# First full version of a pre-norm attention and ternary-FFN layer, with hand-written engine queues and semaphores

A Trainium2 kernel in raw Bass, reviewed for correctness before it was run.

## The reference

~~~python
import numpy as np
import jax
import jax.numpy as jnp
def _softmax(x, axis=-1):
    return jax.nn.softmax(x, axis=axis)
def _gelu(x):
    return jax.nn.gelu(x, approximate=True)
def _silu(x):
    return jax.nn.silu(x)
def _sigmoid(x):
    return jax.nn.sigmoid(x)
def _layernorm(x, axis=-1, eps=1e-05):
    m = jnp.mean(x, axis=axis, keepdims=True)
    v = jnp.var(x, axis=axis, keepdims=True)
    return (x - m) / jnp.sqrt(v + eps)
def _scatter_add(tgt, idx, src, axis=0):
    return tgt.at[idx].add(src)
def _segment_sum(src, seg, n):
    return jax.ops.segment_sum(src, seg, n)
kernel_name = 'mk_seq_preln_d1_jaxref_r8_a942a0'
def setup_inputs(seed: int=0):
    np.random.seed(seed)
    _w = jnp.asarray
    def _L0_attn_setup():
        import jax, jax.numpy as jnp
        import numpy as np
        HEAD_SIZE = 64
        key = jax.random.key(seed)
        ks = jax.random.split(key, 5)
        B, N, D, H, E, O = (2, 256, 128, 16, HEAD_SIZE, 128)
        return {'query': jax.random.normal(ks[0], (B, N, D), dtype=jnp.float32), 'Wq': jax.random.normal(ks[1], (H, D, E), dtype=jnp.float32) / np.sqrt(D), 'Wk': jax.random.normal(ks[2], (H, D, E), dtype=jnp.float32) / np.sqrt(D), 'Wv': jax.random.normal(ks[3], (H, D, E), dtype=jnp.float32) / np.sqrt(D), 'Wp': jax.random.normal(ks[4], (H * E, O), dtype=jnp.float32) / np.sqrt(H * E), 'bp': jnp.zeros((O,), dtype=jnp.float32)}
    _L0_attn_in = _L0_attn_setup()
    def _L0_ffn_setup():
        import jax, jax.numpy as jnp
        import numpy as np
        LN_EPS = 1e-05
        def layer_norm(x, g, b):
            mu = jnp.mean(x, axis=-1, keepdims=True)
            var = jnp.mean(jnp.square(x - mu), axis=-1, keepdims=True)
            return (x - mu) * jax.lax.rsqrt(var + LN_EPS) * g + b
        def ternary_quant(w):
            scale = 1.0 / jnp.clip(jnp.mean(jnp.abs(w)), 1e-05)
            wq = jnp.clip(jnp.round(w * scale), -1.0, 1.0) / scale
            return w + jax.lax.stop_gradient(wq - w)
        key = jax.random.key(seed)
        ks = jax.random.split(key, 3)
        dim, hidden = (128, 512)
        B, S = (8, 128)
        x = jax.random.normal(ks[0], (B, S, dim), dtype=jnp.float32)
        w1 = jax.random.normal(ks[1], (hidden, dim), dtype=jnp.float32) * 0.02
        w2 = jax.random.normal(ks[2], (dim, hidden), dtype=jnp.float32) * 0.02
        return {'x': x, 'ln1_g': jnp.ones((dim,), jnp.float32), 'ln1_b': jnp.zeros((dim,), jnp.float32), 'w1': w1, 'b1': jnp.zeros((hidden,), jnp.float32), 'ln2_g': jnp.ones((hidden,), jnp.float32), 'ln2_b': jnp.zeros((hidden,), jnp.float32), 'w2': w2, 'b2': jnp.zeros((dim,), jnp.float32)}
    _L0_ffn_in = _L0_ffn_setup()
    _d = {'L0_attn_query': _L0_attn_in['query'], 'L0_attn_Wq': _L0_attn_in['Wq'], 'L0_attn_Wk': _L0_attn_in['Wk'], 'L0_attn_Wv': _L0_attn_in['Wv'], 'L0_attn_Wp': _L0_attn_in['Wp'], 'L0_attn_bp': _L0_attn_in['bp'], 'L0_ffn_ln1_g': _L0_ffn_in['ln1_g'], 'L0_ffn_ln1_b': _L0_ffn_in['ln1_b'], 'L0_ffn_w1': _L0_ffn_in['w1'], 'L0_ffn_b1': _L0_ffn_in['b1'], 'L0_ffn_ln2_g': _L0_ffn_in['ln2_g'], 'L0_ffn_ln2_b': _L0_ffn_in['ln2_b'], 'L0_ffn_w2': _L0_ffn_in['w2'], 'L0_ffn_b2': _L0_ffn_in['b2']}
    _x0 = _d['L0_attn_query']
    _d['L0_attn_query'] = jax.random.normal(jax.random.fold_in(jax.random.key(seed), 1), (32, 256, 128), dtype=_x0.dtype)
    del _x0
    return _d
def reference(L0_attn_query, L0_attn_Wq, L0_attn_Wk, L0_attn_Wv, L0_attn_Wp, L0_attn_bp, L0_ffn_ln1_g, L0_ffn_ln1_b, L0_ffn_w1, L0_ffn_b1, L0_ffn_ln2_g, L0_ffn_ln2_b, L0_ffn_w2, L0_ffn_b2):
    def _L0_attn_ref(query, Wq, Wk, Wv, Wp, bp):
        import jax, jax.numpy as jnp
        import numpy as np
        HEAD_SIZE = 64
        B, N, D = query.shape
        H, _, E = Wq.shape
        scale = 1.0 / jnp.sqrt(jnp.asarray(E, query.dtype))
        q = jnp.einsum('bnd,hde->bhne', query, Wq) * scale
        k = jnp.einsum('bmd,hde->bhme', query, Wk)
        v = jnp.einsum('bmd,hde->bhme', query, Wv)
        logits = jnp.einsum('bhne,bhme->bhnm', q, k)
        attn = jax.nn.softmax(logits, axis=-1)
        out = jnp.einsum('bhnm,bhme->bnhe', attn, v)
        out = jnp.swapaxes(out, -1, -2).reshape(B, N, E * H)
        return jnp.dot(out, Wp) + bp
    def _L0_ffn_ref(x, ln1_g, ln1_b, w1, b1, ln2_g, ln2_b, w2, b2):
        import jax, jax.numpy as jnp
        import numpy as np
        LN_EPS = 1e-05
        def layer_norm(x, g, b):
            mu = jnp.mean(x, axis=-1, keepdims=True)
            var = jnp.mean(jnp.square(x - mu), axis=-1, keepdims=True)
            return (x - mu) * jax.lax.rsqrt(var + LN_EPS) * g + b
        def ternary_quant(w):
            scale = 1.0 / jnp.clip(jnp.mean(jnp.abs(w)), 1e-05)
            wq = jnp.clip(jnp.round(w * scale), -1.0, 1.0) / scale
            return w + jax.lax.stop_gradient(wq - w)
        h = layer_norm(x, ln1_g, ln1_b)
        h = jnp.einsum('bsd,hd->bsh', h, ternary_quant(w1)) + b1
        h = jax.nn.gelu(h, approximate=False)
        h = layer_norm(h, ln2_g, ln2_b)
        out = jnp.einsum('bsh,dh->bsd', h, ternary_quant(w2)) + b2
        return out
    x = L0_attn_query
    x = x + _L0_attn_ref(_layernorm(x, axis=-1), L0_attn_Wq, L0_attn_Wk, L0_attn_Wv, L0_attn_Wp, L0_attn_bp)
    x = x + _L0_ffn_ref(_layernorm(x, axis=-1), L0_ffn_ln1_g, L0_ffn_ln1_b, L0_ffn_w1, L0_ffn_b1, L0_ffn_ln2_g, L0_ffn_ln2_b, L0_ffn_w2, L0_ffn_b2)
    return x
_drawn_inputs = setup_inputs
def setup_inputs(seed=0):
    import zlib
    import numpy as np
    out = dict(_drawn_inputs(seed))
    spreads = {'L0_attn_bp': (0.0, 0.1),
     'L0_ffn_ln1_g': (1.0, 0.2),
     'L0_ffn_ln1_b': (0.0, 0.312),
     'L0_ffn_b1': (0.0, 0.1),
     'L0_ffn_ln2_g': (1.0, 0.2),
     'L0_ffn_ln2_b': (0.0, 0.294),
     'L0_ffn_b2': (0.0, 0.1)}
    factors = {}
    for name, (base, spread) in spreads.items():
        noise = np.random.default_rng([zlib.crc32(name.encode()), seed]).standard_normal(out[name].shape)
        drawn = base * np.exp(spread * noise) if base else spread * noise
        out[name] = jnp.asarray(drawn.astype(out[name].dtype))
    for name, factor in factors.items():
        out[name] = (out[name] * factor).astype(out[name].dtype)
    return out
~~~

## The kernel

A first version; none has passed the check yet.

The kernel keeps the whole activation tensor `X` in SBUF. It runs 32 batches of 16-head attention as a software pipeline over five hand-ordered engine queues, then runs the ternary feed-forward block over 64 token tiles. Query and key weights are folded into one matrix per head, and the zero mean of a normalised row frees feature 127 to carry the softmax shift. Each fp32 operand of the large matmuls is split into a high and a low fp16 part, and three of the four products are kept, except in the max matmuls, which use only the high parts. Setup temporaries are released and their space is reused by the feed-forward buffers.

~~~python
from contextlib import ExitStack
import concourse.bass as bass
import numpy as np
from concourse import mybir
F32, F16, BF16 = mybir.dt.float32, mybir.dt.float16, mybir.dt.bfloat16
ALU, ACT, AX = mybir.AluOpType, mybir.ActivationFunctionType, mybir.AxisListType
ROP = bass.bass_isa.ReduceOp
B, N, D = 32, 256, 128
H, E = 16, 64
F = 512
P = 128
NB = N // P
NT = B * NB
HC = H * E // P
FC = F // P
NH = B * H
EPS = 1e-5
TINY = 1e-20
VW = 130
GH = 4
Q_LEAD, MAX_LEAD, PV_LAG = 22, 19, 3
P_RING = 4
XT_RING = 3
class Signal:
    def __init__(self, sem, step=1):
        self.sem, self.step, self.count, self.at = sem, step, 0, {}
class Queues:
    def __init__(self):
        self.of = {name: [] for name in ("sp", "act", "pool", "dve", "pe")}
        self.waited = {}
    def do(self, engine, fn, signal=None, key=None):
        if signal is None:
            self.of[engine].append(fn)
            return
        signal.count += signal.step
        signal.at[key] = signal.count
        self.of[engine].append(lambda e: fn(e).then_inc(signal.sem, signal.step))
    def wait(self, engine, signal, key):
        value = signal.at[key]
        if self.waited.get((engine, signal.sem), 0) >= value:
            return
        self.waited[engine, signal.sem] = value
        self.of[engine].append(lambda e: e.wait_ge(signal.sem, value))
    def replay(self, engine, e):
        for fn in self.of[engine]:
            fn(e)
def layer(nc, x_in, wq_in, wk_in, wv_in, wp_in, bp_in, g1_in, lb1_in, w1_in, b1_in,
          g2_in, lb2_in, w2_in, b2_in, out):
    ctx = ExitStack()
    with ctx:
        def sb(name, shape, dt=F32):
            return ctx.enter_context(nc.sbuf_tensor(name, shape, dt))
        def signal(name, step=1):
            return Signal(ctx.enter_context(nc.semaphore(name)), step)
        q = Queues()
        do, wait = q.do, q.wait
        bank = [ctx.enter_context(nc.psum_tensor(f"bank{i}", [P, 512], F32)) for i in range(8)]
        X = sb("X", [P, NT, D])
        ident = sb("ident", [P, P])
        Mh, Ml = sb("Mh", [P, H, D], F16), sb("Ml", [P, H, D], F16)
        Wvh, Wvl = sb("Wvh", [P, H * E], F16), sb("Wvl", [P, H * E], F16)
        Wph, Wpl = sb("Wph", [P, HC, D], F16), sb("Wpl", [P, HC, D], F16)
        T1h, T1l = sb("T1h", [P, F], F16), sb("T1l", [P, F], F16)
        T2h, T2l = sb("T2h", [P, FC, D], F16), sb("T2l", [P, FC, D], F16)
        bias_rows = sb("bias_rows", [P, F], BF16)
        ones_bf = sb("ones_bf", [P, P], BF16)
        bias2 = sb("bias2", [P, D])
        bp_all = sb("bp_all", [P, D])
        largest = sb("largest", [P, 20])
        s_exp = sb("s_exp", [P, H])
        s_y, s_f1, s_f2 = sb("s_y", [P, 1]), sb("s_f1", [P, 1]), sb("s_f2", [P, 1])
        half = sb("half", [P, 2])
        xn = sb("xn", [P, NB, D])
        xTh = [sb(f"xTh{i}", [P, N], F16) for i in range(XT_RING)]
        xTl = [sb(f"xTl{i}", [P, N], F16) for i in range(XT_RING)]
        Qh = [sb(f"Qh{i}", [P, H, N], F16) for i in range(2)]
        Ql = [sb(f"Ql{i}", [P, H, N], F16) for i in range(2)]
        negmax = [sb(f"negmax{i}", [P, P]) for i in range(2)]
        shift = [sb(f"shift{i}", [H * NB, P], F16) for i in range(2)]
        V = [sb(f"V{i}", [P, NB, H, VW], F16) for i in range(2)]
        p32 = [sb(f"p32_{i}", [P, NB, N]) for i in range(P_RING)]
        ph = [sb(f"ph{i}", [P, NB, N], F16) for i in range(P_RING)]
        pl = [sb(f"pl{i}", [P, NB, N], F16) for i in range(P_RING)]
        o_part = [sb(f"o_part{i}", [P, NB, E]) for i in range(2)]
        O = [sb(f"O{i}", [P, NB, H, E]) for i in range(2)]
        rsum = [sb(f"rsum{i}", [P, NB, H]) for i in range(2)]
        OTh, OTl = sb("OTh", [P, HC, N], F16), sb("OTl", [P, HC, N], F16)
        st0, mv0 = sb("st0", [P, NB, 6]), sb("mv0", [P, NB, 2])
        ve0, r0 = sb("ve0", [P, NB]), sb("r0", [P, NB])
        st1, mv1 = sb("st1", [P, NB, 6]), sb("mv1", [P, NT, 2])
        ve1, r1 = sb("ve1", [P, NT]), sb("r1", [P, NT])
        setup = ExitStack()
        def tmp(name, shape, dt=F32):
            return setup.enter_context(nc.sbuf_tensor(name, shape, dt))
        W = tmp("W", [P, 3, H * E])
        Wlast = tmp("Wlast", [P, 3, H * E])
        WT = O[1][:, :, :, :].rearrange("p t h e -> p (t h e)").rearrange("p (i c d) -> p i c d", i=2, c=HC)
        M32 = O[0][:, :, :, :].rearrange("p t h e -> p (t h e)").rearrange("p (h d) -> p h d", h=H)
        Wp = tmp("Wp", [P, HC, D])
        w1, w2 = tmp("w1", [P, FC, D]), tmp("w2", [P, F])
        g1, lb1, g2, lb2 = tmp("g1", [P, 1]), tmp("lb1", [P, 1]), tmp("g2", [P, FC]), tmp("lb2", [P, FC])
        b1_all = tmp("b1_all", [P, F])
        b2_all = tmp("b2_all", [P, D])
        ones = tmp("ones", [P, P])
        part = tmp("part", [P, 20])
        psums, sums = tmp("psums", [P, 2]), tmp("sums", [P, 2])
        inv = tmp("inv", [P, 20])
        clip, sc, rsc = tmp("clip", [P, 2]), tmp("sc", [P, 2]), tmp("rsc", [P, 2])
        gs1, gs2 = tmp("gs1", [P, 1]), tmp("gs2", [P, FC])
        inv_f1 = tmp("inv_f1", [P, 1])
        wT32 = [Wlast[:, 0, 0:F], Wlast[:, 0, F:2 * F]]
        above = [Wlast[:, 1, 0:F], Wlast[:, 1, F:2 * F]]
        below = [Wlast[:, 2, 0:F], Wlast[:, 2, F:2 * F]]
        tern = [tmp("tern1", [P, F]), tmp("tern2", [P, F])]
        lbrep1, lbrep2 = tmp("lbrep1", [P, P]), tmp("lbrep2", [P, FC, P])
        bn = b1_all
        bpart = [tmp(f"bpart{i}", [P, F], BF16) for i in range(3)]
        s_wl = [signal(f"s_load_{n}", 16) for n in ("w", "last", "wp", "ffn", "rows")]
        s_xl = [signal(f"s_load_x{i}", 16) for i in range(9)]
        w_loaded, last_loaded, wp_loaded, ffn_loaded, rows_loaded = s_wl
        x_of = {}
        edges = [0, 2] + list(range(4, B + 1, 4))
        edges = sorted(set(edges))
        x_tok = x_in.rearrange("b (t p) d -> p (b t) d", p=P)
        def load(dst, src, sig, key, **kw):
            do("sp", lambda e: e.dma_start(dst, src, **kw), sig, key)
        for i, src in enumerate((wq_in, wk_in)):
            load(W[:, i, :].rearrange("p (h e) -> p h e", h=H), src.rearrange("h d e -> d h e"), w_loaded, "w")
        load(W[:, 2, :].rearrange("p (h e) -> p h e", h=H), wv_in.rearrange("h d e -> d h e"), w_loaded, "w")
        for i, src in enumerate((wq_in, wk_in, wv_in)):
            load(Wlast[:, i, :].rearrange("p (h e) -> p h e", h=H),
                 src[:, D - 1, :].partition_broadcast(P), last_loaded, "last")
        def load_x(c):
            a, z = edges[c], edges[c + 1]
            load(X[:, NB * a:NB * z, :], x_tok[:, NB * a:NB * z, :], s_xl[c], "x")
            for b in range(a, z):
                x_of[b] = s_xl[c]
        load_x(0)
        wp_v = wp_in.rearrange("(e c hh) o -> hh e c o", c=HC, hh=2)
        for hh in range(2):
            load(Wp[hh * E:(hh + 1) * E, :, :], wp_v[hh], wp_loaded, "wp")
        load(bp_all[:, :], bp_in.partition_broadcast(P), rows_loaded, "rows")
        load(w1[:, :, :], w1_in.rearrange("(c p) d -> p c d", p=P), ffn_loaded, "ffn")
        load(w2[:, :], w2_in, ffn_loaded, "ffn")
        load(g1[:, :], g1_in.rearrange("(p o) -> p o", o=1), ffn_loaded, "ffn")
        load(lb1[:, :], lb1_in.rearrange("(p o) -> p o", o=1), ffn_loaded, "ffn")
        load(g2[:, :], g2_in.rearrange("(c p) -> p c", p=P), ffn_loaded, "ffn", allow_slow_non_contiguous=True)
        load(lb2[:, :], lb2_in.rearrange("(c p) -> p c", p=P), ffn_loaded, "ffn", allow_slow_non_contiguous=True)
        load(b1_all[:, :], b1_in.partition_broadcast(P), rows_loaded, "rows")
        load(b2_all[:, :], b2_in.partition_broadcast(P), rows_loaded, "rows")
        for c in range(1, len(edges) - 1):
            load_x(c)
        s_const, s_id = signal("s_const"), signal("s_ident")
        do("pool", lambda e: e.memset(ident[:, :], 0.0), s_id, "zero")
        do("pool", lambda e: e.memset(half[:, :], -0.5), s_const, "half")
        wait("pool", s_id, "zero")
        do("pool", lambda e: e.affine_select(out=ident[:, :], in_=ident[:, :], compare_op=ALU.not_equal, fill=1.0,
                                             base=0, pattern=[[-1, P]], channel_multiplier=1), s_id, "ident")
        s_dc = signal("s_dve_const")
        for i in range(2):
            do("dve", lambda e, i=i: e.memset(negmax[i][:, :], 0.0))
            do("dve", lambda e, i=i: e.memset(V[i][:, :, :, 2 * E:2 * E + 1], 1.0))
        do("dve", lambda e: e.memset(xn[:, :, D - 1:D], 1.0))
        do("dve", lambda e: e.memset(ones[:, :], 1.0))
        do("dve", lambda e: e.memset(ones_bf[:, :], 1.0))
        do("dve", lambda e: e.memset(bias_rows[:, :], 0.0), s_dc, "consts")
        s_w = signal("s_weights")
        wait("dve", w_loaded, "w")
        wait("dve", last_loaded, "last")
        for i in range(3):
            do("dve", lambda e, i=i: e.tensor_tensor(W[:, i, :], W[:, i, :], Wlast[:, i, :], ALU.subtract), s_w, f"w{i}")
        s_wt, s_wtc, s_m, s_mc = signal("s_wt"), signal("s_wt_copied"), signal("s_m"), signal("s_m_copied")
        wait("pe", s_id, "ident")
        for i in range(2):
            wait("pe", s_w, f"w{i}")
            for k in range(2):
                ps = bank[2 * i + k]
                for c in range(4):
                    cc = 4 * k + c
                    do("pe", lambda e, ps=ps, c=c, cc=cc, i=i: e.transpose(
                        ps[:, c * P:(c + 1) * P], W[:, i, cc * P:(cc + 1) * P], ident[:, :]),
                        *((s_wt, (i, k)) if c == 3 else ()))
                wait("act", s_wt, (i, k))
                do("act", lambda e, ps=ps, i=i, k=k: e.activation(
                    WT[:, i, 4 * k:4 * k + 4, :], ps[:, :].rearrange("p (c d) -> p c d", c=4), ACT.Copy), s_wtc, (i, k))
        for k in range(4):
            ps, odd, c0 = bank[4 + k], k % 2, 4 * (k // 2)
            rows = slice(odd * E, (odd + 1) * E)
            wait("pe", s_wtc, (1, k // 2))
            for j in range(4):
                do("pe", lambda e, ps=ps, j=j, c0=c0, rows=rows: e.matmul(
                    ps[:, j * D:(j + 1) * D], WT[rows, 0, c0 + j, :], WT[rows, 1, c0 + j, :], start=True, stop=True),
                    *((s_m, k) if j == 3 else ()))
            wait("act", s_m, k)
            do("act", lambda e, ps=ps, odd=odd, c0=c0: e.activation(
                M32[:, :, :].rearrange("p (c hh) d -> p c hh d", hh=2)[:, c0:c0 + 4, odd, :],
                ps[:, :].rearrange("p (c d) -> p c d", c=4), ACT.Copy), s_mc, k)
        s_ft, s_fc = signal("s_ffn_t"), signal("s_ffn_copied")
        wait("pe", ffn_loaded, "ffn")
        for i in range(2):
            wait("pe", s_wtc, (0, i))
            for c in range(FC):
                src = w1[:, c, :] if i == 0 else w2[:, c * P:(c + 1) * P]
                do("pe", lambda e, i=i, c=c, src=src: e.transpose(bank[i][:, c * P:(c + 1) * P], src, ident[:, :]),
                   *((s_ft, i) if c == FC - 1 else ()))
            wait("act", s_ft, i)
            wait("act", s_w, "w2")
            do("act", lambda e, i=i: e.activation(wT32[i], bank[i][:, :], ACT.Copy), s_fc, i)
        def red(dst, src, op=ALU.max, axis=AX.X, key=None):
            do("dve", lambda e: e.tensor_reduce(dst, src, axis, op, apply_absolute_value=True),
               *((s_w, key) if key else ()))
        wait("dve", wp_loaded, "wp")
        wait("dve", ffn_loaded, "ffn")
        wait("dve", s_w, "w2")
        red(part[:, 16:17], W[:, 2, :])
        red(part[:, 17:18], Wp[:, :, :].rearrange("p c o -> p (c o)"))
        red(part[:, 18:19], g1[:, :])
        red(part[:, 19:20], g2[:, :])
        red(psums[:, 0:1], w1[:, :, :].rearrange("p c d -> p (c d)"), ALU.add)
        red(psums[:, 1:2], w2[:, :], ALU.add, key="psums")
        for k in range(4):
            wait("dve", s_mc, k)
        red(part[:, 0:H], M32[:, :, :], key="part")
        s_all = signal("s_all_reduced")
        wait("pool", s_w, "psums")
        do("pool", lambda e: e.partition_all_reduce(sums[:, :], psums[:, :], P, ROP.add), s_all, "sums")
        wait("pool", s_w, "part")
        do("pool", lambda e: e.partition_all_reduce(largest[:, :], part[:, :], P, ROP.max), s_all, "largest")
        n_step = [0]
        def step(fn):
            n_step[0] += 1
            do("dve", fn, s_w, n_step[0])
            wait("dve", s_w, n_step[0])
        wait("dve", s_all, "largest")
        step(lambda e: e.tensor_scalar(largest[:, :], largest[:, :], TINY, None, ALU.max))
        step(lambda e: e.reciprocal(inv[:, :], largest[:, :]))
        do("dve", lambda e: e.tensor_scalar(s_exp[:, :], largest[:, 0:H], float(E) ** -0.5, None, ALU.mult))
        do("dve", lambda e: e.tensor_tensor(s_y[:, :], largest[:, 16:17], largest[:, 17:18], ALU.mult))
        s_hi = signal("s_weight_hi")
        def split(src32, hi, lo, key):
            wait("act", s_w, n_step[0])
            do("act", lambda e: e.activation(hi, src32, ACT.Copy), s_hi, key)
            wait("dve", s_hi, key)
            do("dve", lambda e: e.tensor_tensor(lo, src32, hi, ALU.subtract), s_w, key)
        step(lambda e: e.tensor_tensor(M32[:, :, :], M32[:, :, :], inv[:, 0:H].unsqueeze(2).to_broadcast([P, H, D]), ALU.mult))
        split(M32[:, :, :], Mh[:, :, :], Ml[:, :, :], "M")
        step(lambda e: e.tensor_scalar(W[:, 2, :], W[:, 2, :], inv[:, 16:17], None, ALU.mult))
        split(W[:, 2, :], Wvh[:, :], Wvl[:, :], "Wv")
        step(lambda e: e.tensor_scalar(Wp[:, :, :], Wp[:, :, :], inv[:, 17:18], None, ALU.mult))
        split(Wp[:, :, :], Wph[:, :, :], Wpl[:, :, :], "Wp")
        wait("dve", s_fc, 0)
        wait("dve", s_fc, 1)
        wait("dve", s_all, "sums")
        step(lambda e: e.tensor_scalar(clip[:, :], sums[:, :], 1.0 / (F * D), 1e-5, ALU.mult, ALU.max))
        step(lambda e: e.reciprocal(sc[:, :], clip[:, :]))
        step(lambda e: e.reciprocal(rsc[:, :], sc[:, :]))
        for i in range(2):
            do("dve", lambda e, i=i: e.tensor_scalar(above[i], wT32[i], sc[:, i:i + 1], 0.5, ALU.mult, ALU.is_gt))
            step(lambda e, i=i: e.tensor_scalar(below[i], wT32[i], sc[:, i:i + 1], -0.5, ALU.mult, ALU.is_lt))
            step(lambda e, i=i: e.tensor_tensor(tern[i][:, :], above[i], below[i], ALU.subtract))
        do("dve", lambda e: e.tensor_tensor(s_f1[:, :], rsc[:, 0:1], largest[:, 18:19], ALU.mult))
        do("dve", lambda e: e.tensor_tensor(s_f2[:, :], rsc[:, 1:2], largest[:, 19:20], ALU.mult))
        do("dve", lambda e: e.tensor_scalar(gs2[:, :], g2[:, :], inv[:, 19:20], None, ALU.mult))
        do("dve", lambda e: e.tensor_scalar(lbrep1[:, :], ones[:, :], lb1[:, :], None, ALU.mult))
        for c in range(FC):
            do("dve", lambda e, c=c: e.tensor_scalar(lbrep2[:, c, :], ones[:, :], lb2[:, c:c + 1], None, ALU.mult))
        step(lambda e: e.tensor_scalar(gs1[:, :], g1[:, :], inv[:, 18:19], None, ALU.mult))
        s_fb = signal("s_ffn_bias")
        wait("pe", s_w, n_step[0])
        wait("pe", s_wtc, (1, 0))
        wait("pe", s_wtc, (1, 1))
        do("pe", lambda e: e.matmul(bank[2][:, :], lbrep1[:, :], tern[0][:, :], start=True, stop=True), s_fb, 0)
        for c in range(FC):
            do("pe", lambda e, c=c: e.matmul(bank[3][:, 0:D], lbrep2[:, c, :], tern[1][:, c * D:(c + 1) * D],
                                             start=c == 0, stop=c == FC - 1), *((s_fb, 1) if c == FC - 1 else ()))
        t32 = above
        do("dve", lambda e: e.tensor_scalar(t32[0], tern[0][:, :], gs1[:, :], None, ALU.mult))
        for c in range(FC):
            fn = (lambda e, c=c: e.tensor_scalar(t32[1][:, c * D:(c + 1) * D], tern[1][:, c * D:(c + 1) * D],
                                                 gs2[:, c:c + 1], None, ALU.mult))
            step(fn) if c == FC - 1 else do("dve", fn)
        split(t32[0], T1h[:, :], T1l[:, :], "T1")
        split(t32[1], T2h[:, :, :].rearrange("p c d -> p (c d)"), T2l[:, :, :].rearrange("p c d -> p (c d)"), "T2")
        wait("dve", s_fb, 1)
        wait("dve", rows_loaded, "rows")
        do("dve", lambda e: e.scalar_tensor_tensor(bias2[:, :], bank[3][:, 0:D], rsc[:, 1:2], b2_all[:, :], ALU.mult, ALU.add))
        step(lambda e: e.reciprocal(inv_f1[:, :], s_f1[:, :]))
        step(lambda e: e.scalar_tensor_tensor(bn[:, :], bank[2][:, :], rsc[:, 0:1], b1_all[:, :], ALU.mult, ALU.add))
        step(lambda e: e.tensor_scalar(bn[:, :], bn[:, :], inv_f1[:, :], None, ALU.mult))
        for i in range(3):
            step(lambda e, i=i: e.tensor_copy(bpart[i][:, :], bn[:, :]))
            if i < 2:
                step(lambda e, i=i: e.tensor_tensor(bn[:, :], bn[:, :], bpart[i][:, :], ALU.subtract))
            do("dve", lambda e, i=i: e.tensor_copy(bias_rows[32 * i:32 * i + 1, :], bpart[i][32 * i:32 * i + 1, :]),
               s_w, f"bias{i}")
        last_setup_w = "bias2"
        s_st, s_r0, s_xn, s_xbp = signal("s_ln_stats"), signal("s_ln_root"), signal("s_xn"), signal("s_x_plus_bp")
        s_misc = signal("s_misc_ready")
        s_mhi, s_mlo = signal("s_misc_hi"), signal("s_misc_lo")
        s_q, s_qhi, s_qlo = signal("s_q"), signal("s_q_hi"), signal("s_q_lo")
        s_ms, s_mx = signal("s_max_scores"), signal("s_max")
        s_sh = [signal(f"s_shift{i}", 16) for i in range(2)]
        s_sc, s_exp_done, s_ph, s_pl = signal("s_scores"), signal("s_exp"), signal("s_p_hi"), signal("s_p_lo")
        s_pv, s_o1, s_o, s_on = signal("s_pv"), signal("s_o_part"), signal("s_o"), signal("s_o_normal")
        s_x1 = signal("s_x1_stats")
        sc_bank, ms_bank, pv_bank, q_bank, misc = bank[0:2], bank[2:4], bank[4:6], bank[6], bank[7]
        def misc_free(engine="pe"):
            if s_mlo.count:
                s_mlo.at["last"] = s_mlo.count
                wait(engine, s_mlo, "last")
        def norm_stats(b):
            wait("dve", x_of[b], "x")
            if b:
                wait("dve", s_r0, b - 1)
            for t in range(NB):
                do("dve", lambda e, t=t: e.bn_stats(st0[:, t, :], X[:, NB * b + t, :]), s_st, ("st", b))
            wait("dve", s_st, ("st", b))
            for t in range(NB):
                do("dve", lambda e, t=t: e.bn_aggr(mv0[:, t, :], st0[:, t, :]), s_st, ("mv", b))
        def norm_root(b):
            wait("pool", s_st, ("mv", b))
            wait("pool", s_const, "half")
            do("pool", lambda e: e.tensor_scalar(ve0[:, :], mv0[:, :, 1], EPS, None, ALU.add), s_r0, ("ve", b))
            wait("pool", s_r0, ("ve", b))
            if b:
                wait("pool", s_xn, b - 1)
            do("pool", lambda e: e.tensor_tensor(r0[:, :], ve0[:, :], half[:, :], ALU.pow), s_r0, b)
        def norm_apply(b):
            wait("dve", s_r0, b)
            wait("dve", s_st, ("mv", b))
            if b:
                wait("dve", s_misc, ("xT", b - 1))
            for t in range(NB):
                do("dve", lambda e, t=t: e.tensor_scalar(xn[:, t, 0:D - 1], X[:, NB * b + t, 0:D - 1], mv0[:, t, 0:1],
                                                         r0[:, t:t + 1], ALU.subtract, ALU.mult), s_xn, b)
        def add_bp(b):
            wait("pool", s_xn, b)
            wait("pool", rows_loaded, "rows")
            tiles = X[:, NB * b:NB * b + NB, :]
            do("pool", lambda e: e.tensor_tensor(tiles, tiles, bp_all[:, :].unsqueeze(1).to_broadcast([P, NB, D]), ALU.add),
               s_xbp, b)
        def x_transposed(b):
            r = b % XT_RING
            misc_free()
            wait("pe", s_xn, b)
            wait("pe", s_dc, "consts")
            for t in range(NB):
                do("pe", lambda e, t=t: e.transpose(misc[:, t * P:(t + 1) * P], xn[:, t, :], ident[:, :]),
                   *((s_misc, ("xT", b)) if t == NB - 1 else ()))
            wait("act", s_misc, ("xT", b))
            if b >= XT_RING:
                wait("act", s_sc, H * (b - XT_RING) + H - 1)
                wait("dve", s_sc, H * (b - XT_RING) + H - 1)
            do("act", lambda e: e.activation(xTh[r][:, :], misc[:, 0:N], ACT.Copy), s_mhi, ("xT", b))
            wait("dve", s_mhi, ("xT", b))
            do("dve", lambda e: e.tensor_tensor(xTl[r][:, :], misc[:, 0:N], xTh[r][:, :], ALU.subtract), s_mlo, ("xT", b))
        def queries(g):
            b, h, r = g // H, g % H, (g // H) % XT_RING
            wait("pe", s_mlo, ("xT", b))
            wait("pe", s_w, "M")
            if g >= 2:
                wait("pe", s_qlo, g - 2)
            for j in range(2):
                o = q_bank[:, j * N:(j + 1) * N]
                for n, (m, xt) in enumerate(((Mh, xTh), (Mh, xTl), (Ml, xTh))):
                    do("pe", lambda e, o=o, m=m, xt=xt, j=j, n=n: e.matmul(
                        o, m[:, h + j, :], xt[r][:, :], start=n == 0, stop=n == 2),
                        *((s_q, g) if (j, n) == (1, 2) else ()))
        def queries_out(g):
            b, h = g // H, g % H
            wait("act", s_q, g)
            if b >= 2:
                wait("act", s_sc, g + 1 - 2 * H)
                wait("dve", s_sc, g + 1 - 2 * H)
            src = q_bank[:, :].rearrange("p (j n) -> p j n", j=2)
            hi, lo = Qh[b % 2][:, h:h + 2, :], Ql[b % 2][:, h:h + 2, :]
            do("act", lambda e: e.activation(hi, src, ACT.Copy), s_qhi, g)
            wait("dve", s_qhi, g)
            do("dve", lambda e: e.tensor_tensor(lo, src, hi, ALU.subtract), s_qlo, g)
        def max_scores(g):
            b, h = g // H, g % H
            wait("pe", s_qhi, g - g % 2)
            if g >= 2:
                wait("pe", s_mx, g - 2)
            for t in range(NB):
                do("pe", lambda e, t=t: e.matmul(ms_bank[g % 2][:, t * N:(t + 1) * N], Qh[b % 2][:, h, t * P:(t + 1) * P],
                                                 xTh[b % XT_RING][:, :], start=True, stop=True),
                   *((s_ms, g) if t == NB - 1 else ()))
        def max_out(g):
            b, h = g // H, g % H
            wait("dve", s_ms, g)
            if b >= 2:
                wait("dve", s_misc, ("shift", b - 2))
            do("dve", lambda e: e.tensor_reduce(negmax[b % 2][:, NB * h:NB * h + NB],
                                                ms_bank[g % 2][:, :].rearrange("p (t m) -> p t m", t=NB),
                                                AX.X, ALU.max, negate=True), s_mx, g)
        def shift_rows(b):
            misc_free()
            wait("pe", s_mx, H * b + H - 1)
            do("pe", lambda e: e.transpose(misc[:, 0:P], negmax[b % 2][:, :], ident[:, :]), s_misc, ("shift", b))
            wait("dve", s_misc, ("shift", b))
            if b >= 2:
                wait("dve", s_sh[b % 2], b - 2)
            do("dve", lambda e: e.tensor_copy(shift[b % 2][:, :], misc[0:H * NB, 0:P]), s_mlo, ("shift", b))
            wait("sp", s_mlo, ("shift", b))
            wait("sp", s_qlo, H * b + H - 2)
            do("sp", lambda e: e.dma_start(Qh[b % 2][D - 1:D, :, :].rearrange("p h (t n) -> p (h t) n", t=NB),
                                           shift[b % 2][:, :]), s_sh[b % 2], b)
        def scores(g):
            b, h, r = g // H, g % H, (g // H) % XT_RING
            wait("pe", s_sh[b % 2], b)
            wait("pe", s_qlo, g - g % 2)
            if g >= 2:
                wait("pe", s_exp_done, g - 2)
            for t in range(NB):
                o = sc_bank[g % 2][:, t * N:(t + 1) * N]
                for n, (xt, qq) in enumerate(((xTh, Qh), (xTh, Ql), (xTl, Qh))):
                    do("pe", lambda e, o=o, xt=xt, qq=qq, t=t, n=n: e.matmul(
                        o, xt[r][:, t * P:(t + 1) * P], qq[b % 2][:, h, :], start=n == 0, stop=n == 2),
                        *((s_sc, g) if (t, n) == (NB - 1, 2) else ()))
        def exps(g):
            i = g % P_RING
            wait("act", s_sc, g)
            if g >= P_RING:
                wait("act", s_pl, g - P_RING)
                wait("act", s_ph, g - P_RING)
            do("act", lambda e: e.activation(p32[i][:, :, :], sc_bank[g % 2][:, :].rearrange("p (t n) -> p t n", t=NB),
                                             ACT.Exp, scale=s_exp[:, g % H:g % H + 1]), s_exp_done, g)
        def split_p(g):
            i = g % P_RING
            wait("act", s_exp_done, g)
            if g >= P_RING:
                wait("act", s_pv, g - P_RING)
                wait("pool", s_pv, g - P_RING)
            do("act", lambda e: e.activation(ph[i][:, :, :], p32[i][:, :, :], ACT.Copy), s_ph, g)
            wait("pool", s_ph, g)
            do("pool", lambda e: e.tensor_tensor(pl[i][:, :, :], p32[i][:, :, :], ph[i][:, :, :], ALU.subtract), s_pl, g)
        def values(b, m, half_):
            r, cols = b % XT_RING, slice(half_ * 512, half_ * 512 + 512)
            h0 = half_ * 8
            misc_free()
            wait("pe", s_mlo, ("xT", b))
            wait("pe", s_w, "Wv")
            for n, (xt, w) in enumerate(((xTh, Wvh), (xTh, Wvl), (xTl, Wvh))):
                do("pe", lambda e, xt=xt, w=w, n=n: e.matmul(misc[:, :], xt[r][:, m * P:(m + 1) * P], w[:, cols],
                                                             start=n == 0, stop=n == 2),
                   *((s_misc, ("V", b, m, half_)) if n == 2 else ()))
            key = ("V", b, m, half_)
            src = misc[:, :].rearrange("p (h e) -> p h e", h=8)
            hi, lo = V[b % 2][:, m, h0:h0 + 8, E:2 * E], V[b % 2][:, m, h0:h0 + 8, 0:E]
            wait("act", s_misc, key)
            if b >= 2:
                wait("act", s_pv, H * (b - 2) + H - 1)
                wait("dve", s_pv, H * (b - 2) + H - 1)
            do("act", lambda e: e.activation(hi, src, ACT.Copy), s_mhi, key)
            wait("dve", s_mhi, key)
            do("dve", lambda e: e.tensor_tensor(lo, src, hi, ALU.subtract), s_mlo, key)
        def weighted(g):
            b, h, i = g // H, g % H, g % P_RING
            wait("pe", s_pl, g)
            for m in range(NB):
                wait("pe", s_mlo, ("V", b, m, h // 8))
            if g >= 2:
                wait("pe", s_o, g - 2)
            for t in range(NB):
                for m in range(NB):
                    for pp, lo in ((ph, 0), (pl, E)):
                        do("pe", lambda e, t=t, m=m, pp=pp, lo=lo: e.matmul(
                            pv_bank[g % 2][:, t * N + lo:t * N + 2 * E + 1], pp[i][:, m, t * P:(t + 1) * P],
                            V[b % 2][:, m, h, lo:2 * E + 1], start=m == 0 and lo == 0, stop=m == NB - 1 and lo == E),
                            *((s_pv, g) if (t, m, lo) == (NB - 1, NB - 1, E) else ()))
        def weighted_out(g):
            b, h = g // H, g % H
            src = pv_bank[g % 2][:, :].rearrange("p (t n) -> p t n", t=NB)
            wait("act", s_pv, g)
            if g >= 2:
                wait("act", s_o, g - 2)
            do("act", lambda e: e.activation(o_part[g % 2][:, :, :], src[:, :, E:2 * E], ACT.Copy), s_o1, g)
            wait("dve", s_o1, g)
            if b >= 2:
                wait("dve", s_misc, ("OT", b - 2, h // GH))
                wait("dve", s_on, (b - 2, h // GH))
            do("dve", lambda e: e.reciprocal(rsum[b % 2][:, :, h], src[:, :, 2 * E]))
            do("dve", lambda e: e.tensor_tensor(O[b % 2][:, :, h, :], src[:, :, 0:E], o_part[g % 2][:, :, :], ALU.add), s_o, g)
        def normalise(b, k):
            h0 = GH * k
            wait("pool", s_o, H * b + h0 + GH - 1)
            tile = O[b % 2][:, :, h0:h0 + GH, :]
            do("pool", lambda e: e.tensor_tensor(tile, tile, rsum[b % 2][:, :, h0:h0 + GH].unsqueeze(3)
                                                 .to_broadcast([P, NB, GH, E]), ALU.mult), s_on, (b, k))
        def outputs_transposed(b, k):
            misc_free()
            wait("pe", s_on, (b, k))
            key = ("OT", b, k)
            for cc in range(2):
                for t in range(NB):
                    h0 = GH * k + 2 * cc
                    do("pe", lambda e, cc=cc, t=t, h0=h0: e.transpose(
                        misc[:, (cc * NB + t) * P:(cc * NB + t + 1) * P],
                        O[b % 2][:, t, h0:h0 + 2, :].rearrange("p h e -> p (h e)"), ident[:, :]),
                        *((s_misc, key) if (cc, t) == (1, NB - 1) else ()))
            src = misc[:, :].rearrange("p (c n) -> p c n", c=2)
            hi, lo = OTh[:, 2 * k:2 * k + 2, :], OTl[:, 2 * k:2 * k + 2, :]
            wait("act", s_misc, key)
            if b:
                wait("act", s_misc, ("y", b - 1))
                wait("dve", s_misc, ("y", b - 1))
            do("act", lambda e: e.activation(hi, src, ACT.Copy), s_mhi, key)
            wait("dve", s_mhi, key)
            do("dve", lambda e: e.tensor_tensor(lo, src, hi, ALU.subtract), s_mlo, key)
        def project(b, t):
            if t == 0:
                misc_free()
                wait("pe", s_mlo, ("OT", b, H // GH - 1))
                wait("pe", s_w, "Wp")
            for c in range(HC):
                for n, (o, w) in enumerate(((OTh, Wph), (OTh, Wpl), (OTl, Wph))):
                    do("pe", lambda e, c=c, n=n, o=o, w=w: e.matmul(
                        misc[:, t * D:(t + 1) * D], o[:, c, t * P:(t + 1) * P], w[:, c, :],
                        start=(c, n) == (0, 0), stop=(c, n) == (HC - 1, 2)),
                        *((s_misc, ("y", b)) if (t, c, n) == (NB - 1, HC - 1, 2) else ()))
        def residual(b):
            wait("dve", s_misc, ("y", b))
            wait("dve", s_xbp, b)
            tiles = X[:, NB * b:NB * b + NB, :]
            do("dve", lambda e: e.scalar_tensor_tensor(tiles, misc[:, 0:NB * D].rearrange("p (t d) -> p t d", t=NB),
                                                       s_y[:, :], tiles, ALU.mult, ALU.add), s_mlo, ("y", b))
        def ffn_stats(b):
            wait("dve", s_mlo, ("y", b))
            for t in range(NB):
                do("dve", lambda e, t=t: e.bn_stats(st1[:, t, :], X[:, NB * b + t, :]), s_x1, ("st", b))
            wait("dve", s_x1, ("st", b))
            for t in range(NB):
                do("dve", lambda e, t=t: e.bn_aggr(mv1[:, NB * b + t, :], st1[:, t, :]), s_x1, ("mv", b))
        s_r1 = signal("s_ffn_root")
        def ffn_root(b):
            tl = slice(NB * b, NB * b + NB)
            wait("pool", s_x1, ("mv", b))
            do("pool", lambda e: e.tensor_scalar(ve1[:, tl], mv1[:, tl, 1], 1.0 + EPS, EPS * EPS, ALU.mult, ALU.add),
               s_r1, ("ve", b))
            wait("pool", s_r1, ("ve", b))
            do("pool", lambda e: e.tensor_tensor(r1[:, tl], ve1[:, tl], half[:, :], ALU.pow), s_r1, b)
        def batch_work(b, s):
            ok = lambda c: 0 <= c < B
            if s == 4 and ok(b + 2):
                norm_stats(b + 2)
                norm_root(b + 2)
            if s == 6 and ok(b + 2):
                norm_apply(b + 2)
                add_bp(b + 2)
            if s == 8 and ok(b + 2):
                x_transposed(b + 2)
            if s in (3, 4, 11, 12) and ok(b + 1):
                values(b + 1, s % 2 if s > 4 else 1 - s % 2, int(s > 4))
            if s == 13 and ok(b + 1):
                shift_rows(b + 1)
            for k, (at, back) in enumerate(((9, 0), (14, 0), (1, 1), (5, 1))):
                if s == at and ok(b - back):
                    outputs_transposed(b - back, k)
            for k, (at, back) in enumerate(((7, 0), (11, 0), (15, 0), (3, 1))):
                if s == at and ok(b - back):
                    normalise(b - back, k)
            if s in (6, 7) and ok(b - 1):
                project(b - 1, s - 6)
            if s == 7 and ok(b - 1):
                residual(b - 1)
            if s == 10 and ok(b - 1):
                ffn_stats(b - 1)
                ffn_root(b - 1)
        live = lambda g: 0 <= g < NH
        for t in range(-2 * H + 4, NH + H - 2):
            if live(t):
                scores(t)
                exps(t)
            if live(t - PV_LAG):
                weighted(t - PV_LAG)
                weighted_out(t - PV_LAG)
            if live(t):
                split_p(t)
            if live(t + MAX_LEAD):
                max_scores(t + MAX_LEAD)
            if t % 2 == 0 and live(t + Q_LEAD):
                queries(t + Q_LEAD)
                queries_out(t + Q_LEAD)
            if live(t + MAX_LEAD):
                max_out(t + MAX_LEAD)
            batch_work(t // H, t % H)
        setup.close()
        y = [sb(f"y{i}", [P, D]) for i in range(2)]
        yTh = [sb(f"yTh{i}", [P, P], F16) for i in range(2)]
        yTl = [sb(f"yTl{i}", [P, P], F16) for i in range(2)]
        a = [sb(f"a{i}", [P, F]) for i in range(2)]
        z = [sb(f"z{i}", [P, F]) for i in range(2)]
        zTh = [sb(f"zTh{i}", [P, FC, P], F16) for i in range(2)]
        zTl = [sb(f"zTl{i}", [P, FC, P], F16) for i in range(2)]
        st2 = [sb(f"st2_{i}", [P, 6]) for i in range(2)]
        mv2 = [sb(f"mv2_{i}", [P, 2]) for i in range(2)]
        ve2 = [sb(f"ve2_{i}", [P, 1]) for i in range(2)]
        r2 = [sb(f"r2_{i}", [P, 1]) for i in range(2)]
        nm2 = [sb(f"nm2_{i}", [P, 1]) for i in range(2)]
        s_y1, s_yt, s_yhi, s_ylo = signal("s_ffn_y"), signal("s_ffn_yT"), signal("s_ffn_y_hi"), signal("s_ffn_y_lo")
        s_pre, s_a, s_st2, s_r2, s_nm2 = (signal(f"s_ffn_{n}") for n in ("pre", "gelu", "stats2", "root2", "negmean"))
        s_z, s_zt, s_zhi, s_zlo = (signal(f"s_ffn_{n}") for n in ("z", "zT", "z_hi", "z_lo"))
        s_xb, s_f, s_out = signal("s_ffn_x_plus_bias"), signal("s_ffn_out"), signal("s_ffn_sum")
        s_store = signal("s_store", 16)
        yT_bank, pre_bank, z_bank, f_bank = bank[0:2], bank[2:4], bank[4:6], bank[6:8]
        STORE = 4
        def f_y(i):
            k = i % 2
            wait("dve", s_r1, i // NB)
            if i >= 2:
                wait("dve", s_yt, i - 2)
            do("dve", lambda e: e.tensor_scalar(y[k][:, :], X[:, i, :], mv1[:, i, 0:1], r1[:, i:i + 1],
                                                ALU.subtract, ALU.mult), s_y1, i)
            wait("pool", s_y1, i)
            do("pool", lambda e: e.tensor_tensor(X[:, i, :], X[:, i, :], bias2[:, :], ALU.add), s_xb, i)
        def f_yT(i):
            k = i % 2
            wait("pe", s_y1, i)
            if i >= 2:
                wait("pe", s_ylo, i - 2)
            do("pe", lambda e: e.transpose(yT_bank[k][:, 0:P], y[k][:, :], ident[:, :]), s_yt, i)
            wait("act", s_yt, i)
            if i >= 2:
                wait("act", s_pre, i - 2)
                wait("dve", s_pre, i - 2)
            do("act", lambda e: e.activation(yTh[k][:, :], yT_bank[k][:, 0:P], ACT.Copy), s_yhi, i)
            wait("dve", s_yhi, i)
            do("dve", lambda e: e.tensor_tensor(yTl[k][:, :], yT_bank[k][:, 0:P], yTh[k][:, :], ALU.subtract), s_ylo, i)
        def f_hidden(i):
            k = i % 2
            wait("pe", s_ylo, i)
            if i >= 2:
                wait("pe", s_a, i - 2)
            do("pe", lambda e: e.matmul(pre_bank[k][:, :], ones_bf[:, :], bias_rows[:, :], start=True, stop=False))
            do("pe", lambda e: e.matmul(pre_bank[k][:, :], yTh[k][:, :], T1h[:, :], start=False, stop=False))
            do("pe", lambda e: e.matmul(pre_bank[k][:, :], yTh[k][:, :], T1l[:, :], start=False, stop=False))
            do("pe", lambda e: e.matmul(pre_bank[k][:, :], yTl[k][:, :], T1h[:, :], start=False, stop=True), s_pre, i)
            wait("act", s_pre, i)
            if i >= 2:
                wait("act", s_z, i - 2)
                wait("act", s_st2, ("st", i - 2))
            do("act", lambda e: e.activation(a[k][:, :], pre_bank[k][:, :], ACT.Gelu, scale=s_f1[:, :]), s_a, i)
            wait("dve", s_a, i)
            if i >= 2:
                wait("dve", s_st2, ("mv", i - 2))
                wait("dve", s_r2, i - 2)
            do("dve", lambda e: e.bn_stats(st2[k][:, :], a[k][:, :]), s_st2, ("st", i))
            wait("dve", s_st2, ("st", i))
            if i >= 2:
                wait("dve", s_nm2, i - 2)
            do("dve", lambda e: e.bn_aggr(mv2[k][:, :], st2[k][:, :]), s_st2, ("mv", i))
            wait("pool", s_st2, ("mv", i))
            do("pool", lambda e: e.tensor_scalar(ve2[k][:, :], mv2[k][:, 1:2], EPS, None, ALU.add), s_r2, ("ve", i))
            wait("pool", s_r2, ("ve", i))
            if i >= 2:
                wait("pool", s_z, i - 2)
                wait("pool", s_nm2, i - 2)
            do("pool", lambda e: e.tensor_tensor(r2[k][:, :], ve2[k][:, :], half[:, 0:1], ALU.pow), s_r2, i)
        def f_norm(i):
            k = i % 2
            wait("dve", s_r2, i)
            if i >= 2:
                wait("dve", s_z, i - 2)
            do("dve", lambda e: e.scalar_tensor_tensor(nm2[k][:, :], mv2[k][:, 0:1], -1.0, r2[k][:, :], ALU.mult, ALU.mult),
               s_nm2, i)
            wait("act", s_nm2, i)
            if i >= 2:
                wait("act", s_zt, i - 2)
            do("act", lambda e: e.activation(z[k][:, :], a[k][:, :], ACT.Identity, scale=r2[k][:, :], bias=nm2[k][:, :]),
               s_z, i)
        def f_zT(i):
            k = i % 2
            wait("pe", s_z, i)
            if i >= 2:
                wait("pe", s_zlo, i - 2)
            for c in range(FC):
                do("pe", lambda e, c=c: e.transpose(z_bank[k][:, c * P:(c + 1) * P], z[k][:, c * P:(c + 1) * P], ident[:, :]),
                   *((s_zt, i) if c == FC - 1 else ()))
            wait("act", s_zt, i)
            if i >= 2:
                wait("act", s_f, i - 2)
                wait("dve", s_f, i - 2)
            src = z_bank[k][:, :].rearrange("p (c n) -> p c n", c=FC)
            do("act", lambda e: e.activation(zTh[k][:, :, :], src, ACT.Copy), s_zhi, i)
            wait("dve", s_zhi, i)
            do("dve", lambda e: e.tensor_tensor(zTl[k][:, :, :], src, zTh[k][:, :, :], ALU.subtract), s_zlo, i)
        def f_out(i):
            k = i % 2
            wait("pe", s_zlo, i)
            if i >= 2:
                wait("pe", s_out, i - 2)
            for c in range(FC):
                for n, (zz, w) in enumerate(((zTh, T2h), (zTh, T2l), (zTl, T2h))):
                    do("pe", lambda e, c=c, n=n, zz=zz, w=w: e.matmul(
                        f_bank[k][:, 0:D], zz[k][:, c, :], w[:, c, :], start=(c, n) == (0, 0), stop=(c, n) == (FC - 1, 2)),
                        *((s_f, i) if (c, n) == (FC - 1, 2) else ()))
            wait("dve", s_f, i)
            wait("dve", s_xb, i)
            do("dve", lambda e: e.scalar_tensor_tensor(X[:, i, :], f_bank[k][:, 0:D], s_f2[:, :], X[:, i, :],
                                                       ALU.mult, ALU.add), s_out, i)
            if i % STORE == STORE - 1:
                wait("sp", s_out, i)
                tl = slice(i + 1 - STORE, i + 1)
                do("sp", lambda e: e.dma_start(out.rearrange("b (t p) d -> p (b t) d", p=P)[:, tl, :], X[:, tl, :]),
                   s_store, i)
        for eng in ("pe", "pool"):
            wait(eng, s_w, last_setup_w)
        wait("pe", s_mlo, ("y", B - 1))
        for i in range(NT + 5):
            if i < NT:
                f_y(i)
                f_yT(i)
            if 0 <= i - 1 < NT:
                f_hidden(i - 1)
            if 0 <= i - 2 < NT:
                f_norm(i - 2)
            if 0 <= i - 3 < NT:
                f_zT(i - 3)
            if 0 <= i - 4 < NT:
                f_out(i - 4)
        wait("sp", s_store, NT - 1)
        block = ctx.enter_context(nc.Block())
        @block.sync
        def _(e):
            q.replay("sp", e)
        @block.scalar
        def _(e):
            q.replay("act", e)
        @block.gpsimd
        def _(e):
            q.replay("pool", e)
        @block.vector
        def _(e):
            q.replay("dve", e)
        @block.tensor
        def _(e):
            q.replay("pe", e)
_INS = ["L0_attn_query", "L0_attn_Wq", "L0_attn_Wk", "L0_attn_Wv", "L0_attn_Wp", "L0_attn_bp",
        "L0_ffn_ln1_g", "L0_ffn_ln1_b", "L0_ffn_w1", "L0_ffn_b1", "L0_ffn_ln2_g", "L0_ffn_ln2_b", "L0_ffn_w2", "L0_ffn_b2"]
def kernel(**inputs):
    from concourse import bacc
    from concourse.bass_utils import run_bass_kernel_spmd
    nc = bacc.Bacc("TRN2", target_bir_lowering=False, num_devices=1)
    arrays, args = {}, []
    for name in _INS:
        a = np.ascontiguousarray(inputs[name])
        arrays[f"in_{name}"] = a
        args.append(nc.dram_tensor(f"in_{name}", a.shape, mybir.dt.from_np(a.dtype), kind="ExternalInput").ap())
    result = nc.dram_tensor("result", (B, N, D), F32, kind="ExternalOutput").ap()
    layer(nc, *args, result)
    r = run_bass_kernel_spmd(nc, [arrays], core_ids=[0])
    return r.results[0]["result"]
~~~

## The check

The check is the build for the chip, then a run in the instruction-level simulator with its race detector on. The run must end, and the outputs must be finite and agree with the reference within bounds. The ways it can end:

A. it passes
B. a data race: two accesses to the same memory (SBUF, PSUM or DRAM) that nothing orders, a PSUM bank conflict among them
C. a semaphore race: a wait that different increments can meet, or an increment or clear that is not ordered with a wait and can change what the wait sees
D. deadlock or hang: instructions wait on each other for ever, whether the build finds the cycle, the simulator stops, or the run times out
E. NaN or inf turns up in an output or on the way
F. wrong values: finite, but they differ from the reference by more than the check allows
G. a read of memory that was never written or still holds another tile's data, or an access out of bounds
H. the build refuses the kernel: no space, an operand or instruction that the hardware rules do not allow, or a check of the builder such as low-precision accumulation
I. the chip stops the program with an error

## The review, before the run

**Deadlock and counts.** `wait` looks up `signal.at[key]` when the program is generated, so every wait names an instruction generated earlier. Generation order is then a valid order for all queues, and no cycle is possible. The remaining risk is a missing key, so the schedule was traced.
- `x_transposed(b)` falls at 16b-24, `queries(16b)` at 16b-22, and the last `max_out` of b at 16b-4. `shift_rows(b)` follows at 16b-3 and `scores(16b)` at 16b.
- `values(2,…)` starts at t=19 and needs `s_pv` 15, made at t=18.
- `normalise(b,3)` at s=3 needs `s_o` of head 15, made at s=2.
- The loop ends at t=525, past `ffn_stats(31)` at t=522.

**Semaphores.** Each compute semaphore has one incrementing engine. Load semaphores shared by several DMAs are waited on only at their full total (48, 48, 32, 96, 48). `s_sh[b % 2]` has one DMA in flight, because `wait("dve", s_sh[b % 2], b - 2)` precedes the next one. `s_store` is waited on only at 256.

**PSUM.**
- `misc` has five kinds of user. Each PE writer calls `misc_free()`, and DVE always reads last.
- `project` skips that call at t=1, but nothing else uses `misc` between s=6 and s=7.
- Outside setup, ACT and DVE never read one bank together, since DVE waits on `s_mhi`, `s_qhi`, `s_o1`, `s_yhi` or `s_zhi`.
- Setup reads of banks 4–7 reach PE through DVE's `s_mc` wait and `wait("pe", s_w, n_step[0])`.
- In `weighted`, the first matmul starts all 129 columns and the `pl` matmuls add to columns 64–128. The t=1 start clears the bank's bits only after t=0 is complete. The Trainium skill's PSUM page says such a start clears bits and leaves data.

**Buffers in flight.**
- `Qh` row 127: `sp` waits on `s_mlo` (max matmuls read, shift written) and on `s_qlo` of g=16b+14. That entry itself waited for score 16(b-2)+15.
- The `xTh` ring of 3 waits on `s_sc`, `ph`/`pl` on `s_pv`, `p32` on `s_pl` and `s_ph`. `O` waits on the transposes, and `rsum` on `s_on`.
- Same-engine hazards carry explicit waits, or a later own-engine wait covers them (`mv0`, `st1`, `ve0`).
- `WT` and `M32` alias `O`. DVE has waited for `s_mc` and `s_hi` before `O` is written.
- Feed-forward buffers over released temporaries are ordered by `wait(eng, s_w, last_setup_w)`. The key `"bias2"` does exist, from `f"bias{i}"` with i=2.

**Space.** Permanent tensors take about 154.7 kB per partition and temporaries about 45.9 kB, so 200.6 kB in all. The Trainium skill's SBUF page gives about 208 KiB usable, which is 213 kB. Roughly 12 kB remain.

**Layouts and numerics.**
- Subtracting `Wlast` makes row 127 of each weight exactly zero, so M has a zero last row and column. `xn` column 127 is 1 and its low part is 0, so the shift enters exactly once.
- `"(e c hh) o -> hh e c o"` matches the e·16+h order of the reference.
- The double norm collapses to v(1+eps)+eps², which is what `ffn_root` computes.
- Ternary thresholds are strict at 0.5, matching round-half-even.
- The bias is carried as three bf16 rows, at partitions 0, 32 and 64.
- fp16 ranges hold, since each weight is divided by its largest magnitude.

**Unwritten reads.** `negmax` is zeroed, the V ones column is set, and V column 129 is never read. `bias_rows` is zeroed first.

**Operand rules.** GpSimd never touches PSUM, and each DVE instruction has at most one PSUM input.

**Least trusted.** The shift DMA pairs a `[1, 32, 128]` destination with a `[32, 128]` source, and the builder must accept equal element counts. Many lambdas also slice setup tensors at replay, after `setup.close()`. `ALU.pow` on GpSimd is a third builder question. All three concern acceptance and leave ordering unaffected.

Chances: A 0.63, B 0.09, C 0.03, D 0.02, E 0.02, F 0.06, G 0.03, H 0.11, I 0.01.

Forecast: A

## The result

The version passed the check.

## Why

No earlier try, and no run with a part left out, is shown. The pass itself, with the race detector on, is the only run. What follows rests on the code; every slip named is not run.

**Progress.** `wait` evaluates `signal.at[key]` while the queues are generated, so each wait names increments already generated. Generation order therefore satisfies every queue, and each compute semaphore has one incrementing engine. A wrong lead can fail before any run: with `Q_LEAD` at 26, `queries(16b)` falls at t=16b-26, ahead of `x_transposed(b)` at 16b-24, and the lookup fails.

**The shift row.** The max matmuls must read row 127 of `Qh` as zero, and the score matmuls must read the shift there. `wait("sp", s_mlo, ("shift", b))` comes after the transpose, which waited for all of `s_mx`, so every max matmul has read the row. `wait("sp", s_qlo, H * b + H - 2)` ensures the last `Qh` pair is written. That pair had waited for score 16(b-2)+15, the last user of the old row. `wait("pe", s_sh[b % 2], b)` holds the scores. Without the `s_mlo` wait the DMA could read `shift` too early and overwrite a row still being read.

**The bank `misc`.** In the attention pipeline its last reader is always DVE, which first waits on `s_mhi` wherever ACT reads too. `misc_free()` waits for the newest `s_mlo`. `project` at t=1 omits it safely: s=6 and s=7 hold no other user, and it writes columns 128–255 of the same result. A `values` call moved between them would overwrite the projection.

**Accumulation in `weighted`.** Only `start=m == 0 and lo == 0` starts a group, over all 129 columns, and the `pl` matmuls add to columns 64–128. With `start=m == 0`, the first `pl` matmul would overwrite the high product and the row sum. It would also clear the bits of columns 0–63, because on the Trainium skill's PSUM page a start clears the whole bank in the quadrants written.

**The borrowed feature.** `norm_apply` writes only `xn[:, t, 0:D - 1]`, leaving the ones column intact. Subtracting `Wlast` zeroes row 127 of each weight, so M has a zero last row and column. The low parts of row 127 are zero, so the shift enters once. Its fp16 rounding is the same for every key of a query and cancels in the softmax. Writing `0:D` would multiply the shift by a key's feature and give wrong attention.

**Setup memory.** `O` holds `WT` and `M32` first; DVE, which later writes `O`, has waited for `s_mc` and `s_hi`. `wT32` lies over `Wlast`, and `wait("act", s_w, "w2")` holds that copy until all three subtractions are done. DVE runs all its setup before its first `s_xn` increment, so PE's wait on `s_xn` in `x_transposed(0)` also covers the setup reads of banks 2 and 3.

**Numbers.** The collapsed root v(1+eps)+eps² is exact algebra, and strict 0.5 thresholds match round-half-even.

**Space.** About 200.5 kB is allocated at the peak, against about 213 kB.

The pass settles that the builder accepts the shift DMA, the slices taken after `setup.close()`, and `ALU.pow` on GpSimd. It does not show how far inside the bounds the error lies, how fast the kernel is, or whether every wait is needed.

## On a chip

A chip run is not shown. The Trainium skill's ScalarE page measures `Exp` off by up to 165 ULP. Run time and the error margin on silicon rest on nothing shown.

## The review in hindsight

The forecast was right. Two steps settled progress. The first was that every wait looks up an already generated increment, which removes deadlock in one argument. The second was tracing the schedule with trip numbers until no key was missing. The space sum and the borrowed-feature argument also hold.

Two steps were thinner than they looked. The review says the feed-forward buffers over released temporaries "are ordered by `wait(eng, s_w, last_setup_w)`". That line covers only PE and Pool, while DVE and ACT write most of those buffers. What orders them is that DVE itself waited on `s_hi`, `s_fb` and `s_all` during setup, and that ACT's writes follow `s_yt` or `s_pre`. Since PE and Pool have both waited on later DVE increments by then, the quoted wait adds nothing.

For setup banks the review closes only 4–7. Banks 0 and 1 reach PE through DVE's `s_fc` waits and PE's `wait("pe", s_w, n_step[0])`. Banks 2 and 3 reach it through PE's first wait on `s_xn`, in `x_transposed(0)`. The `Wlast` reuse by `wT32` was not mentioned either. None of these hides a fault.

The doubts kept at the end were all about acceptance by the builder, which reading this code alone could not close.

## What to carry to other kernels

In a hand-synchronised pipeline, check first whether each wait's value comes from an increment already generated. If so, these waits form no cycle, though a DMA that does not complete can still hang the run. Check next that each compute semaphore has one incrementing engine, then the DMA semaphores, the data order and missing keys.
For memory used again after setup, list every engine that writes the new buffer and find the wait that orders that engine; a wait on other engines proves nothing by itself.
Where groups share a PSUM bank, check that a start comes only once the earlier group in that bank is complete, because a start clears the bits of the whole bank in the quadrants it writes.
